# A change to a kernel

A Trainium2 kernel in raw Bass. Each change is traced through the code before it is run; then its result is given, and at the end why.

## The inputs

From the reference program:

~~~python
kernel_name = 'mk_flamingo_gated_d2_seqx_r4_d2bd43'
~~~

The reference program's inputs, by name, type and shape:

~~~text
x: float32 [128, 128, 256]
ctx_1024: float32 [128, 128, 256]
mask_BxSxS2_ik1: int32 [128, 128, 128]
g_xattn: float32 [2]
g_ffn: float32 [2]
L0_ffn_kernel: bfloat16 [256, 256]
L0_ffn_input_scale: float32 [1]
L0_ffn_kernel_scale: float32 [1]
L0_ffn_bias: bfloat16 [256]
L1_xattn_Wq: float32 [256, 256]
L1_xattn_bq: float32 [256]
L1_xattn_Wk: float32 [256, 256]
L1_xattn_bk: float32 [256]
L1_xattn_Wv: float32 [256, 256]
L1_xattn_bv: float32 [256]
L1_xattn_Wo: float32 [256, 256]
L1_xattn_bo: float32 [256]
L1_ffn_weight: float32 [256, 256]
L1_ffn_gamma: float32 [256]
L1_ffn_beta: float32 [256]
~~~

## The kernel

This version passes the check below. Parts that the changes do not touch are left out, as marked.

~~~python
from contextlib import ExitStack
import concourse.bass as bass
from concourse import mybir
FP32 = mybir.dt.float32
BF16 = mybir.dt.bfloat16
I32 = mybir.dt.int32
U32 = mybir.dt.uint32
ALU = mybir.AluOpType
ACT = mybir.ActivationFunctionType
AX = mybir.AxisListType
P = 128
D = 256
H = 16
# ... lines 14 to 16 left out
DC = D // P
# ... lines 18 to 20 left out
RING = 4
UNROLL = 2 * RING
EPS = 1e-5
SCALE = float(DH) ** -0.5
# ... lines 25 to 34 left out
def build(nc, x, ctx, mask, g_xattn, g_ffn, f8_kernel, in_scale, kernel_scale, f8_bias,
          wq, bq, wk, bk, wv, bv, wo, bo, w_tern, gamma, beta, out):
    NB = x.shape[0]
    x_d = x.rearrange("b s d -> s b d")
# ... lines 39 to 44 left out
    with stack:
        def sb(name, shape, dt):
            return stack.enter_context(nc.sbuf_tensor(name, shape, dt))
        def ps(name, shape, dt):
            return stack.enter_context(nc.psum_tensor(name, shape, dt))
        def sem(name):
            return stack.enter_context(nc.semaphore(name))
        X = sb("X", [P, NB * D], FP32)
        identf = sb("identf", [P, P], FP32)
        ident = sb("ident", [P, P], BF16)
        gate = sb("gate", [P, 4], FP32)
        scales = sb("scales", [P, 4], FP32)
        inv_sk = sb("inv_sk", [P, 1], FP32)
        f8_bias_bc = sb("f8_bias_bc", [P, D], BF16)
        f8_w = sb("f8_w", [P, DC, D], BF16)
# ... lines 60 to 68 left out
        eps_col = sb("eps_col", [P, 2], FP32)
        zeros = sb("zeros", [P, D], BF16)
        stat4 = sb("stat4", [P, NB, 2], FP32)
        rstd4 = sb("rstd4", [P, NB], FP32)
        absmax = sb("absmax", [P, NB], FP32)
        QK = [sb(f"QK{n}", [P, G, 2, HG * DH], FP32) for n in range(RING)]
        parts = [sb(f"parts{n}", [P, G * 2 * HG, BLK, DH], BF16) for n in range(2)]
        stk = [sb(f"stk{n}", [P, 2, H, P], BF16) for n in range(2)]
        rest = sb("rest", [P, 2 * D], FP32)
        V = [sb(f"V{n}", [P, H, VW], FP32) for n in range(RING)]
        probs = [sb(f"probs{n}", [P, HG, P], FP32) for n in range(2)]
        U = [t[:, :, :, :].rearrange("p g w n -> p (g w n)").rearrange("p (c t) -> p c t", c=4) for t in QK]
        UM = [parts[n // 2][:, n % 2 * 16:n % 2 * 16 + 16, :, :].rearrange("p a b d -> p (a b d)").bitcast(FP32)
              .rearrange("p (c e t) -> p c e t", c=4, e=2) for n in range(RING)]
        a_probs = [stk[0][:, n, :, :].rearrange("p h t -> p (h t)").bitcast(FP32)
                   .rearrange("p (h t) -> p h t", h=H // 2) for n in range(2)]
        spare = stk[1][:, :, :, :].rearrange("p w h t -> p (w h t)").bitcast(FP32)
        a_t, a_e = spare[:, 0:2 * D], spare[:, 2 * D:4 * D]
        a_ctx = [spare[:, (4 + n) * D:(5 + n) * D] for n in range(RING)]
        a_xn = [rest[:, n * D:(n + 1) * D] for n in range(2)]
# ... lines 89 to 95 stand in the diff
        stat = [sb(f"stat{n}", [P, 2], FP32) for n in range(RING)]
        rstd = [sb(f"rstd{n}", [P, 2], FP32) for n in range(RING)]
        stat_f = [sb(f"stat_f{n}", [P, 2], FP32) for n in range(2)]
        rstd_f = [sb(f"rstd_f{n}", [P, 2], FP32) for n in range(2)]
        nmax = sb("nmax", [P, H], FP32)
        shift = sb("shift", [P, 2 * H], BF16)
        shift_T = sb("shift_T", [2 * H, P], BF16)
        rden = sb("rden", [P, H], FP32)
        attn = sb("attn", [P, D], FP32)
        ff_xy = sb("ff_xy", [P, 2, D], BF16)
        ff_t = sb("ff_t", [P, D], FP32)
        ff_e = sb("ff_e", [P, D], FP32)
        a_y = ff_t[:, :].bitcast(BF16).rearrange("p (b n) -> p b n", b=2)
        ff_qq = sb("ff_qq", [P, 2, D], BF16)
        ff_q = [ff_qq[:, n, :] for n in range(2)]
        ff_qT2 = sb("ff_qT2", [P, 2 * DC, P], BF16)
        ff_qT = ff_qT2[:, 0:DC, :]
        heads_eo = sb("heads_eo", [P, 2], FP32)
        a_stat = sb("a_stat", [P, 2, 4, 2], FP32)
        a_rstd = sb("a_rstd", [P, 2, 4], FP32)
# ... lines 116 to 121 stand in the diff
        attn_nT = in_T[:, 0:DC, :]
        c_x = [t[:, :, :, :].rearrange("p g w n -> p (g w n)")[:, 0:D] for t in QK]
        c_q = [t[:, :, :, :].rearrange("p g w n -> p (g w n)")[:, D:2 * D] for t in QK]
        mask_t = [ff_q[n].bitcast(I32) for n in range(2)]
        mask_z = zeros[:, 0:P]
        mask_b = [f8_w[:, n // 2, n % 2 * P:(n % 2 + 1) * P] for n in range(RING)]
        mask_T = [f8_bias_bc[:, n * P:(n + 1) * P] for n in range(2)]
        mask_s = [sb(f"mask_s{n}", [P, 3], FP32) for n in range(RING)]
# ... lines 130 to 135 left out
        bank_m = ps("bank_m", [P, 512], FP32)
        bank_tb = [b[:, :].bitcast(BF16) for b in bank_t]
        bank_mb = bank_m[:, :].bitcast(BF16)
# ... lines 139 to 153 left out
        pool_own = sem("pool_own")
        vec_own = sem("vec_own")
        x_in = [sem(f"x_in{n}") for n in range(UNROLL)]
        ctx_in = [sem(f"ctx_in{n}") for n in range(RING)]
        mask_in = [sem(f"mask_in{n}") for n in range(2)]
        stats_made = sem("stats_made")
        rstd_made = sem("rstd_made")
        xn_made = sem("xn_made")
# ... lines 162 to 165 left out
        v_made = sem("v_made")
# ... lines 167 to 170 left out
        max_read = sem("max_read")
        shift_made = sem("shift_made")
        shift_Td = sem("shift_Td")
        shift_out = sem("shift_out")
        shift_in = sem("shift_in")
        scores = sem("scores")
        probs_made = sem("probs_made")
        attn_made = sem("attn_made")
        attn_out = sem("attn_out")
        attn_back = sem("attn_back")
        attn_read = sem("attn_read")
        fstats_made = sem("fstats_made")
# ... lines 183 to 188 stand in the diff
        attn_x = sem("attn_x")
        x_added = sem("x_added")
        fq_made = sem("fq_made")
        fq_T = sem("fq_T")
        fq_out = sem("fq_out")
        fy_made = sem("fy_made")
# ... lines 195 to 220 left out
        stored = [sem(f"stored{n}") for n in range(RING)]
        def head(n, which, h):
            return stk[n][:, which, h, :]
        def part(n, b, which=None):
# ... lines 225 to 231 left out
        def steps(run, lo, hi, first, last, engine, close=lambda: None):
            def outside(i):
                run(i, i % RING, lambda off: 0 <= i + off < NB)
# ... lines 235 to 237 left out
            with engine.Fori(first, last - UNROLL + 1, UNROLL) as i:
                for k in range(UNROLL):
                    run(i + k, (first + k) % RING, lambda off: True)
# ... lines 241 to 243 left out
        def steps_a(run, engine, close=lambda: None):
            def outside(i):
                run(i, i % UNROLL, lambda off: 0 <= i + off < NB)
                close()
            for i in range(A_LO, A_FIRST):
                outside(i)
            with engine.Fori(A_FIRST, A_LAST - UNROLL + 1, UNROLL) as i:
                for k in range(UNROLL):
                    run(i + k, (A_FIRST + k) % UNROLL, lambda off: True)
# ... lines 253 to 259 stand in the diff
                return X[:, b * D:(b + 1) * D]
            return X[:, bass.ds(b * D, D)]
        def xs2(b):
            if isinstance(b, int):
                return X[:, b * D:(b + 2) * D]
            return X[:, bass.ds(b * D, 2 * D)]
        def at(t, b):
            return t[:, b, :] if isinstance(b, int) else t[:, bass.ds(b, 1), :].rearrange("p o n -> p (o n)")
# ... lines 268 to 270 left out
        def _(sp):
            for tile, src in ((gate[:, 0:2], rows(g_xattn)), (gate[:, 2:4], rows(g_ffn)),
                              (scales[:, 0:1], rows(in_scale)), (scales[:, 1:2], rows(kernel_scale)),
                              (f8_bias_bc[:, :], rows(f8_bias)),
                              (f8_w[:, :, :], f8_kernel.rearrange("(c p) n -> p c n", p=P)),
# ... lines 276 to 278 left out
                sp.dma_start(tile, src).then_inc(consts_in, 16)
            for n, w in enumerate((wq, wk, wv, wo, w_tern)):
                sp.dma_start(X[:, (NB - 10 + 2 * n) * D:(NB - 8 + 2 * n) * D].rearrange("p (c n) -> p c n", c=DC),
                             w.rearrange("(c p) n -> p c n", p=P)).then_inc(weights_in, 16)
            def step_a(i, k, live):
                if live(3):
                    if live(-1):
                        sp.wait_ge(slot_used, 1)
# ... lines 287 to 294 stand in the diff
            with sp.Fori(A_FIRST, A_LAST - UNROLL + 1, UNROLL) as i:
                for k in range(UNROLL):
                    step_a(i + k, (A_FIRST + k) % UNROLL, lambda off: True)
            for i in range(A_LAST, A_HI):
                step_a(i, i % UNROLL, lambda off, i=i: 0 <= i + off < NB)
            sp.drain().then_inc(pass_ends[0], 1)
            sp.wait_ge(pass_ends[0], 5)
            def step_b(i, k, live):
                if live(4):
                    if live(2):
                        sp.wait_ge(ctx_used, 1)
                        sp.sem_inc(ctx_used, -1)
                    s = k % 2
                    sp.dma_start(ctx_t[s], at(ctx_d, i + 4)).then_inc(ctx_in[s], 16)
                    if live(2):
                        sp.wait_ge(mask_used, 1)
                        sp.sem_inc(mask_used, -1)
                    sp.dma_start(mask_t[k % 2], at(mask_d, i + 4)).then_inc(mask_in[k % 2], 16)
                if live(0):
                    sp.wait_ge(shift_out, 1)
                    sp.sem_inc(shift_out, -1)
                    sp.dma_start(stk[k % 2][SHIFT_ROW:SHIFT_ROW + 2, 0, :, :], shift_T[:, :]).then_inc(shift_in, 16)
            steps(step_b, B_LO, B_HI, B_FIRST, B_LAST, sp)
            sp.drain().then_inc(pass_ends[1], 1)
            sp.wait_ge(pass_ends[1], 5)
            def step_c(i, k, live):
                sp.wait_ge(x_done, 1)
                sp.sem_inc(x_done, -1)
                sp.dma_start(at(out_d, i), xs(i)).then_inc(stored[k], 16)
            with sp.Fori(0, NB - UNROLL + 1, UNROLL) as i:
                for k in range(UNROLL):
                    step_c(i + k, k % RING, None)
            for k in range(RING):
                sp.wait_ge(stored[k], 16 * (NB // RING))
        @block.gpsimd
        def _(pool):
            own = [0]
            def mine(ins):
                own[0] += 1
                ins.then_inc(pool_own, 1)
            def settle():
                pool.wait_ge(pool_own, own[0])
# ... lines 337 to 341 left out
            mine(nc.gpsimd.memset(ident[:, :], 0.0))
            mine(nc.gpsimd.memset(identf[:, :], 0.0))
            settle()
            for m in (ident, identf):
                nc.gpsimd.affine_select(out=m[:, :], in_=m[:, :], compare_op=ALU.not_equal, fill=1.0, base=0,
                                        pattern=[[-1, P]], channel_multiplier=1).then_inc(ident_made, 1)
            mine(nc.gpsimd.memset(eps_col[:, 0:1], EPS))
            mine(nc.gpsimd.memset(eps_col[:, 1:2], -0.5))
            mine(nc.gpsimd.memset(zeros[:, :], 0.0))
            mine(nc.gpsimd.memset(zero_col[:, :], 0.0))
            mine(nc.gpsimd.memset(sh, 0.0))
# ... lines 353 to 356 left out
            def inverse_root(dst, tmp, var):
                mine(nc.gpsimd.tensor_tensor(tmp, var, eps_col[:, 0:1], ALU.add))
                settle()
                return nc.gpsimd.tensor_tensor(dst, tmp, eps_col[:, 1:2], ALU.pow)
            def split_parts(k2, k4):
                pool.wait_ge(high_made, 1)
                pool.sem_inc(high_made, -1)
                nc.gpsimd.tensor_tensor(rest[:, :].rearrange("p (h d) -> p h d", d=DH),
                                        QK[k4][:, :, :, :].rearrange("p g w (h d) -> p (g w h) d", d=DH),
                                        part(k2, 0), ALU.subtract).then_inc(rest_made, 1)
            def split_low(k2):
                pool.wait_ge(mid_made, 1)
                pool.sem_inc(mid_made, -1)
                nc.gpsimd.tensor_tensor(part(k2, 2), rest[:, :].rearrange("p (h d) -> p h d", d=DH),
# ... lines 371 to 383 stand in the diff
                    pool.sem_inc(in_out, -1)
                    mine(nc.gpsimd.tensor_scalar(UM[s][:, :, 0, :], U[s], heads_eo[:, 0:1], 0.0, ALU.mult, ALU.add))
                    nc.gpsimd.tensor_scalar(UM[s][:, :, 1, :], U[s], heads_eo[:, 1:2], 0.0, ALU.mult, ALU.add)\
                      .then_inc(m_made, 1)
                    v_ins = nc.gpsimd.tensor_scalar(V[s][:, :, 0:DH], a_ctx[s].rearrange("p (h d) -> p h d", d=DH),
                                                    gate[:, 0:1], 0.0, ALU.mult, ALU.add)
                    if live(5):
                        mine(v_ins)
                        settle()
                        pool.sem_inc(v_made, 1)
# ... lines 394 to 418 stand in the diff
            pool.wait_ge(pass_ends[0], 5)
            def step_b(i, k, live):
                if live(-3):
                    pool.wait_ge(fstats_made, 1)
                    pool.sem_inc(fstats_made, -1)
                    s = (k + 1) % 2
                    inverse_root(rstd_f[s][:, 0:1], rstd_f[s][:, 1:2], stat_f[s][:, 1:2]).then_inc(frstd_made, 1)
                if live(3):
                    pool.wait_ge(stats_made, 1)
                    pool.sem_inc(stats_made, -1)
                    s = (k + 3) % RING
                    inverse_root(rstd[s][:, 0:1], rstd[s][:, 1:2], stat[s][:, 1:2]).then_inc(rstd_made, 1)
                if live(-4):
                    pool.wait_ge(last_normed, 1)
                    pool.sem_inc(last_normed, -1)
                    mine(nc.gpsimd.tensor_tensor(ff_t[:, :], ff_t[:, :], gamma_bc[:, :], ALU.mult))
                    settle()
                    nc.gpsimd.tensor_tensor(ff_t[:, :], ff_t[:, :], beta_bc[:, :], ALU.add).then_inc(last_scaled, 1)
                if live(2):
                    split_parts(k % 2, k % 2)
                    mine(nc.gpsimd.tensor_tensor(xs(i + 2), xs(i + 2), bo_bc[:, :], ALU.add))
# ... lines 440 to 442 left out
            nc.gpsimd.partition_all_reduce(nmax[:, 1:2], nmax[:, 0:1], P, bass.bass_isa.ReduceOp.max)\
# ... lines 444 to 446 left out
            def step_c(k):
                pool.wait_ge(c_scaled, 1)
                pool.sem_inc(c_scaled, -1)
                nc.gpsimd.tensor_tensor(c_q[k], c_q[k], beta_bc[:, :], ALU.add)\
# ... lines 451 to 455 left out
        def _(act):
            act.wait_ge(consts_in, 16 * 12)
            nc.scalar.activation(gate[:, :], gate[:, :], ACT.Tanh).then_inc(gates_made, 1)
# ... lines 459 to 465 left out
            def copy_stack(k2, g, bank=None):
                act.wait_ge(stack_T, g + 1)
                bank = g % 2 if bank is None else bank
                nc.scalar.activation(stk[k2][:, :, g * HG:(g + 1) * HG, :].rearrange("p w h t -> p w (h t)"),
                                     bank_tb[bank].rearrange("p (w n) -> p w n", w=2), ACT.Copy).then_inc(stack_out, 1)
            def exp_group(g):
                act.wait_ge(scores, g + 1)
                nc.scalar.activation(probs[g % 2][:, :, :], bank_exp[g % 2][:, :, :], ACT.Exp,
                                     scale=SCALE).then_inc(probs_made, 1)
            def copy_shift():
                act.wait_ge(shift_Td, 1)
                act.sem_inc(shift_Td, -1)
                nc.scalar.activation(shift_T[:, :], bank_xb[0][0:2 * H, 0:P], ACT.Copy).then_inc(shift_out, 1)
            def copy_attn():
                act.wait_ge(attn_made, 1)
                act.sem_inc(attn_made, -1)
                nc.scalar.activation(attn_T[:, :, :].rearrange("p g t -> p (g t)"), bank_o[:, :], ACT.Copy)\
                  .then_inc(attn_out, 1)
            def high(k2, k4):
                nc.scalar.activation(part(k2, 0), QK[k4][:, :, :, :].rearrange("p g w (h d) -> p (g w h) d", d=DH),
                                     ACT.Copy).then_inc(high_made, 1)
            def mid(k2):
                act.wait_ge(rest_made, 1)
                act.sem_inc(rest_made, -1)
                nc.scalar.activation(part(k2, 1), rest[:, :].rearrange("p (h d) -> p h d", d=DH), ACT.Copy)\
                  .then_inc(mid_made, 1)
            def exp_pair_of(n):
                act.wait_ge(scores, 1)
                act.sem_inc(scores, -1)
                nc.scalar.activation(a_probs[n], exp_pair[:, :, :, :].rearrange("p i h t -> p (i h) t"), ACT.Exp,
                                     scale=SCALE).then_inc(probs_made, 1)
            def normed(dst, b, s, n):
                return nc.scalar.activation(dst, xs(b), ACT.Identity, bias=a_shift[:, s, n:n + 1],
# ... lines 499 to 537 stand in the diff
            act.wait_ge(pass_ends[0], 5)
            def step_b(i, k, live):
                if live(2):
                    act.wait_ge(in_Td, 1)
                    act.sem_inc(in_Td, -1)
                    nc.scalar.activation(in_T[:, :, :].rearrange("p c t -> p (c t)"), bank_t[1][:, :], ACT.Copy)\
# ... lines 544 to 558 left out
                if live(-2):
                    act.wait_ge(cn_T, 1)
                    act.sem_inc(cn_T, -1)
                    nc.scalar.activation(attn_nT.rearrange("p c t -> p (c t)"), bank_m[:, 0:D],
                                         ACT.Copy).then_inc(cn_out, 1)
# ... lines 564 to 567 left out
                if live(0):
# ... lines 569 to 571 left out
                    nc.scalar.activation(mask_T[k % 2], bank_xb[1][:, 0:P], ACT.Copy).then_inc(mask_out, 1)
# ... lines 573 to 582 left out
            def step_c(i, k, live):
                if live(3):
# ... lines 585 to 587 left out
                    nc.scalar.activation(c_q[s], c_x[s], ACT.Copy, scale=col(rstd4, i + 3)).then_inc(c_scaled, 1)
                if live(0):
                    act.wait_ge(fq_T, 1)
                    act.sem_inc(fq_T, -1)
                    nc.scalar.activation(ff_qT[:, :, :].rearrange("p c t -> p (c t)"), bank_tb[0][:, 0:D], ACT.Copy)\
                      .then_inc(fq_out, 1)
            steps(step_c, -3, NB, 0, NB - UNROLL, act)
        @block.vector
        def _(vec):
            own = [0]
            def mine(ins):
                own[0] += 1
                ins.then_inc(vec_own, 1)
                return own[0]
            def settle(n=None):
                vec.wait_ge(vec_own, own[0] if n is None else n)
# ... lines 604 to 649 left out
            v.reduce_sum(nmax[:, 0:1], absw, AX.X).then_inc(tern_sum, 1)
# ... lines 651 to 664 left out
            v.tensor_tensor(wt, above, below, ALU.subtract).then_inc(tern_sum, 1)
# ... lines 666 to 674 left out
            v.tensor_tensor(alpha[:, :], alpha[:, :], gate[:, 3:4], ALU.mult).then_inc(setup_done, 1)
            hand_back()
            def normed(dst, b, mean, rs):
                return v.tensor_scalar(dst, xs(b), mean, rs, ALU.subtract, ALU.mult)
            def parts_copies(k2):
# ... lines 680 to 685 left out
                for which, same, pair in ((0, 3, 5), (1, 5, 3)):
                    todo.append((two(k2, which, pair), two(k2, which, 1)))
                    for b in range(2):
                        todo.append((part(k2, same + b, which), part(k2, 0, which)))
                return [lambda n=n: copy(*todo[n], n == 5) for n in range(6)]
            def max_group(g):
                vec.wait_ge(max_scores, g + 1)
                last = v.tensor_reduce(nmax[:, g * HG:(g + 1) * HG], bank_max[g % 2][:, :, :], axis=AX.X,
                                       op=ALU.max, negate=True)
                if g < G - 2:
                    last.then_inc(max_read, 1)
                else:
                    mine(last)
            def shift_high():
                vec.sem_inc(max_scores, -G)
                settle()
                return mine(v.tensor_copy(shift[:, 0:H], nmax[:, :]))
            def shift_low(n_hi):
                settle(n_hi)
                v.tensor_tensor(shift[:, H:2 * H], nmax[:, :], shift[:, 0:H], ALU.subtract).then_inc(shift_made, 1)
            bank_oh = bank_o[:, :].rearrange("p (h c) -> p h c", h=H)
            def attn_normed():
                return v.tensor_tensor(attn[:, :].rearrange("p (h d) -> p h d", d=DH), bank_oh[:, :, 0:DH],
# ... lines 709 to 770 stand in the diff
                                         ALU.mult))
                    settle()
                    mine(v.tensor_scalar(a_e.bitcast(U32), a_t.bitcast(U32), EXPONENT, None, ALU.bitwise_and))
                    settle()
                    v.tensor_scalar(a_e, a_e, F8_LEAST, F8_ROUND, ALU.max, ALU.mult).then_inc(grid_made, 1)
# ... lines 776 to 785 left out
            def step_b(i, k, live):
                here, nxt = k % 2, (k + 1) % 2
                s2, s3 = (k + 2) % RING, (k + 3) % RING
                view = lambda t: t.rearrange("p (g n) -> p g n", g=G)
                if live(2):
                    n_bias = mine(v.tensor_scalar(ff_e[:, :], bqk_bc[:, 0, :], mask_s[s2][:, 2:3], None, ALU.mult))
                if live(-3):
                    vec.wait_ge(y_made, 1)
                    vec.sem_inc(y_made, -1)
                    n_x = mine(v.scalar_tensor_tensor(xs(i - 3), bank_m[:, D:2 * D], gate[:, 1:2], xs(i - 3),
                                                      ALU.mult, ALU.add))
                if live(0):
                    max_group(0)
                if live(-3):
                    settle(n_x)
                    vec.sem_inc(y_read, 1)
                    n_bnf = mine(v.bn_stats(st6f[:, :], xs(i - 3)))
                if live(0):
                    max_group(1)
                if live(-3):
                    settle(n_bnf)
                    v.bn_aggr(stat_f[nxt][:, :], st6f[:, :]).then_inc(fstats_made, 1)
# ... lines 808 to 811 left out
                if live(3):
                    n_bn = mine(v.bn_stats(st6[:, :], xs(i + 3)))
# ... lines 814 to 816 left out
                if live(3):
                    settle(n_bn)
                    v.bn_aggr(stat[s3][:, :], st6[:, :]).then_inc(stats_made, 1)
                if live(-4):
# ... lines 821 to 826 left out
                    normed(ff_t[:, :], i - 4, stat_f[here][:, 0:1], rstd_f[here][:, 0:1]).then_inc(last_normed, 1)
# ... lines 828 to 850 left out
                if live(0):
                    max_group(3)
                    n_hi = shift_high()
                if live(2):
                    vec.wait_ge(v_proj, 1)
                    vec.sem_inc(v_proj, -1)
                    v.tensor_tensor(V[s2][:, :, 0:DH], bank_t[1][:, 0:D].rearrange("p (h d) -> p h d", d=DH),
                                    bv_bc[:, :].rearrange("p (h d) -> p h d", d=DH), ALU.add).then_inc(qkv_read, 1)
# ... lines 859 to 863 left out
                if live(3):
                    vec.wait_ge(rstd_made, 1)
                    vec.sem_inc(rstd_made, -1)
                    normed(xn, i + 3, stat[s3][:, 0:1], rstd[s3][:, 0:1]).then_inc(xn_made, 1)
# ... lines 868 to 872 left out
                if live(1):
                    vec.wait_ge(last_T, 1)
                    vec.sem_inc(last_T, -1)
                    v.tensor_copy(stk[nxt][:, :, (G - 1) * HG:, :].rearrange("p w h t -> p w (h t)"),
                                  bank_tb[1].rearrange("p (w n) -> p w n", w=2)).then_inc(last_out, 1)
# ... lines 878 to 885 left out
            v.tensor_reduce(nmax[:, 0:1], absmax[:, :], axis=AX.X, op=ALU.max).then_inc(scale_in, 1)
# ... lines 887 to 897 left out
            def c_step(i, k, live):
# ... lines 899 to 908 left out
                if live(-1):
                    vec.wait_ge(fy_made, 1)
                    vec.sem_inc(fy_made, -1)
                    v.scalar_tensor_tensor(xs(i - 1), bank_max[nxt][:, :, :].rearrange("p h t -> p (h t)")[:, 0:D],
                                           nmax[:, 4:5], xs(i - 1), ALU.mult, ALU.add).then_inc(x_done, 1)
# ... lines 914 to 919 left out
        def _(pe):
            pe.wait_ge(ident_made, 2)
            pe.wait_ge(weights_in, 16 * 5)
            mm = nc.tensor.matmul
# ... lines 924 to 936 left out
            mm(bank_m[:, 0:1], ones, nmax[:, 0:1], start=True, stop=True).then_inc(tern_tot, 1)
            pe.wait_ge(tern_sum, 2)
            mm(bank_m[:, 1:3], ones, nmax[:, 3:5], start=True, stop=True).then_inc(tern_tot, 1)
# ... lines 940 to 942 left out
            def max_group(k2, g, masked=None):
                if g >= 2:
                    pe.wait_ge(max_read, g - 1)
# ... lines 946 to 954 left out
            def exp_group(k2, g, masked=None):
                if g >= 2:
                    pe.wait_ge(probs_made, g - 1)
# ... lines 958 to 961 left out
                for j in range(HG):
                    h = g * HG + j
                    last = mm(bank_exp[g % 2][:, j, :], head(k2, 1, h), head(k2, 0, h),
                              start=masked is None, stop=True, skip_group_check=True)
                last.then_inc(scores, 1)
            def weigh_group(k4, g):
                pe.wait_ge(probs_made, g + 1)
                for j in range(HG):
                    h = g * HG + j
                    last = mm(bank_o[32 * j:32 * j + VW, g * P:(g + 1) * P], V[k4][:, h, :], probs[g % 2][:, j, :],
                              start=True, stop=True)
                if g == G - 1:
                    last.then_inc(attn_made, 1)
            def stack_group(k2, g, bank, copied, signal=stack_T):
                if copied:
                    pe.wait_ge(stack_out, copied)
                for w in range(2):
                    for j in range(HG):
                        n = w * HG + j
                        last = nc.tensor.transpose(
                            bank_tb[bank][:, n * P:(n + 1) * P],
                            parts[k2][:, (g * 2 + w) * HG + j, :, :].rearrange("p b d -> p (b d)"), ident[:, :])
                last.then_inc(signal, 1)
            def shift_transpose():
                pe.wait_ge(shift_made, 1)
                pe.sem_inc(shift_made, -1)
                pe.wait_ge(max_read, G - 2)
                pe.sem_inc(max_read, -(G - 2))
                nc.tensor.transpose(bank_xb[0][0:2 * H, 0:P], shift[:, :], ident[:, :]).then_inc(shift_Td, 1)
            def attn_transpose():
                pe.wait_ge(attn_out, 1)
                pe.sem_inc(attn_out, -1)
# ... lines 994 to 1005 stand in the diff
                            last = mm(max_pair[:, r % 2, 2 * c:2 * c + 2, :], U[now][32 * r:32 * r + 32, c, :],
                                      UM[now][32 * r:32 * r + 32, DC + c, :, :],
                                      start=True, stop=True, skip_group_check=True)
                        if c == DC - 1:
                            last.then_inc(max_scores, 1)
                    if before is not None:
                        for r in (hi, hi + 1):
                            last = mm(exp_pair[:, r % 2, 2 * c:2 * c + 2, :], U[before][32 * r:32 * r + 32, DC + c, :],
                                      UM[before][32 * r:32 * r + 32, c, :, :],
                                      start=False, stop=True, skip_group_check=True)
                        if c == DC - 1:
                            last.then_inc(scores, 1)
            def weigh_pair(k4, n):
                pe.wait_ge(probs_made, 1)
                pe.sem_inc(probs_made, -1)
                for c in range(DC):
                    for j in range(HG):
                        r, e = 2 * n + j // 2, j % 2
                        last = mm(bank_o[32 * j:32 * j + VW, (2 * c + n) * P:(2 * c + n + 1) * P],
                                  V[k4][:, 8 * c + 2 * r + e, :], a_probs[n][:, r % 2 * HG + 2 * c + e, :],
                                  start=True, stop=True)
# ... lines 1027 to 1043 stand in the diff
                    pe.sem_inc(xn_made, -1)
                    pe.wait_ge(ctx_in[s], 16)
                    pe.sem_inc(ctx_in[s], -16)
                    for n in range(2 * DC):
                        src = (a_xn[(k + 1) % 2], a_ctx[s])[n // DC]
# ... lines 1049 to 1090 stand in the diff
            def step_b(i, k, live):
                here, nxt, last4 = k % 2, (k + 1) % 2, (k + 3) % RING
                if live(0):
                    pe.wait_ge(last_out, 1)
                    pe.sem_inc(last_out, -1)
                if live(2):
                    s = k % 2
                    pe.wait_ge(xn_made, 1)
                    pe.sem_inc(xn_made, -1)
# ... lines 1100 to 1106 left out
                if live(0):
                    pe.wait_ge(stack_out, G - 1)
                    pe.sem_inc(stack_out, -(G - 1))
                    max_group(here, 0, mask_b[k % RING])
                    max_group(here, 1, mask_b[k % RING])
                if live(-2):
                    attn_transpose()
# ... lines 1114 to 1181 left out
                if live(-1):
                    weigh_group(last4, 3)
                    pe.sem_inc(probs_made, -G)
# ... lines 1185 to 1187 left out
            def step_c(k):
# ... lines 1189 to 1194 left out
                pe.wait_ge(fq_out, 1)
                pe.sem_inc(fq_out, -1)
# ... lines 1197 to 1199 left out
                last.then_inc(fy_made, 1)
# ... lines 1201 to 1222 left out
~~~

## The check

Each version is built for the chip and then run in the instruction-level simulator with its race detector on. The run must end, and the outputs must be finite and agree with the reference within bounds. A version can fail by a data race, a semaphore race, a deadlock, NaN or inf, wrong values, a read of memory that it has not written, or a refusal by the build. The simulator fills memory that was never written with NaN and refuses most reads of bytes that still belong to an earlier tile.

## Change 1, to the kernel above

~~~diff
--- before.py
+++ after.py
@@ -89,7 +89,7 @@
         probs_b = [t[:, :, :].rearrange("p h t -> p (h t)").bitcast(BF16) for t in probs]
         sh = probs_b[0][:, 0:4 * P]
         ones_b = probs_b[0][:, 4 * P:5 * P]
-        sh_T = probs_b[1][:, 0:4 * P]
+        sh_T = [probs_b[1][:, n * 4 * P:(n + 1) * 4 * P] for n in range(2)]
         attn_T = sb("attn_T", [P, G, P], FP32)
         st6 = sb("st6", [P, 6], FP32)
         st6f = sb("st6f", [P, 6], FP32)
@@ -116,6 +116,7 @@
         a_shift = sb("a_shift", [P, 2, 4], FP32)
         a_var = sb("a_var", [P, 4], FP32)
         zero_col = sb("zero_col", [P, 1], FP32)
+        a_nmax = sb("a_nmax", [P, 2, H], FP32)
         xn = ff_xy[:, :, :].rearrange("p c n -> p (c n)").bitcast(FP32)
         ctx_t = [QK[2][:, :, :, :].rearrange("p g w n -> p (g w n)")[:, n * D:(n + 1) * D] for n in range(2)]
         in_T = QK[3][:, :, :, :].rearrange("p g w n -> p g (w n)")
@@ -183,6 +184,8 @@
         frstd_made = sem("frstd_made")
         grid_made = sem("grid_made")
         norm_made = sem("norm_made")
+        stats_read = sem("stats_read")
+        y_used = sem("y_used")
         fx_made = sem("fx_made")
         m_made = sem("m_made")
         y_out = sem("y_out")
@@ -253,7 +256,7 @@
                 close()
             for i in range(A_LAST, A_HI):
                 outside(i)
-        A_LO, A_HI, A_FIRST, A_LAST = -6, NB + 5, 6, 6 + (NB - 12) // UNROLL * UNROLL
+        A_LO, A_HI, A_FIRST, A_LAST = -7, NB + 7, 8, 8 + (NB - 16) // UNROLL * UNROLL
         B_LO, B_HI, B_FIRST, B_LAST = -4, NB + 4, 4, 4 + (NB - 8) // UNROLL * UNROLL
         def xs(b):
             if isinstance(b, int):
@@ -287,8 +290,8 @@
                         sp.sem_inc(slot_used, -1)
                     s = (k + 3) % RING
                     sp.dma_start(a_ctx[s], at(ctx_d, i + 3)).then_inc(ctx_in[s], 16)
-                if live(6):
-                    sp.dma_start(xs(i + 6), at(x_d, i + 6)).then_inc(x_in[(k + 6) % UNROLL], 16)
+                if live(7):
+                    sp.dma_start(xs(i + 7), at(x_d, i + 7)).then_inc(x_in[(k + 7) % UNROLL], 16)
             for i in range(A_LO, A_FIRST):
                 step_a(i, i % UNROLL, lambda off, i=i: 0 <= i + off < NB)
             sp.wait_ge(tern_made, 1)
@@ -371,13 +374,28 @@
                                         part(k2, 1), ALU.subtract).then_inc(low_made, 1)
             def step_a(i, k, live):
                 odd = k % 2 == 1
-                if odd and live(-5):
+                if not odd and live(-6):
                     pool.wait_ge(grid_made, 1)
                     pool.sem_inc(grid_made, -1)
                     mine(nc.gpsimd.tensor_tensor(a_t, a_t, a_e, ALU.add))
                     settle()
                     nc.gpsimd.tensor_tensor(ff_qq[:, :, :].rearrange("p b n -> p (b n)"), a_t, a_e, ALU.subtract)\
                       .then_inc(fq_made, 1)
+                if odd and (live(3) or live(-5)):
+                    s = k // 2 % 2
+                    pool.wait_ge(stats_made, 1)
+                    pool.sem_inc(stats_made, -1)
+                    mine(nc.gpsimd.tensor_tensor(a_var[:, :], a_stat[:, s, :, 1],
+                                                 eps_col[:, 0:1].broadcast_to([P, 4]), ALU.add))
+                    mine(nc.gpsimd.tensor_tensor(a_shift[:, s, :], zero_col[:, 0:1].broadcast_to([P, 4]),
+                                                 a_stat[:, s, :, 0], ALU.subtract))
+                    settle()
+                    pool.sem_inc(stats_read, 1)
+                    mine(nc.gpsimd.tensor_tensor(a_rstd[:, s, :], a_var[:, :],
+                                                 eps_col[:, 1:2].broadcast_to([P, 4]), ALU.pow))
+                    settle()
+                    nc.gpsimd.tensor_tensor(a_shift[:, s, :], a_shift[:, s, :], a_rstd[:, s, :], ALU.mult)\
+                      .then_inc(norm_made, 1)
                 if live(1):
                     s = (k + 1) % RING
                     pool.wait_ge(in_out, 1)
@@ -394,25 +412,11 @@
                         pool.sem_inc(slot_used, 1)
                     else:
                         v_ins.then_inc(v_made, 1)
-                if live(-2):
+                if live(-3):
                     pool.wait_ge(attn_x, 1)
                     pool.sem_inc(attn_x, -1)
                     pool.sem_inc(attn_read, 1)
-                    nc.gpsimd.tensor_tensor(xs(i - 2), xs(i - 2), attn[:, :], ALU.add).then_inc(x_added, 1)
-                if odd and (live(3) or live(-3)):
-                    s = k // 2 % 2
-                    pool.wait_ge(stats_made, 1)
-                    pool.sem_inc(stats_made, -1)
-                    mine(nc.gpsimd.tensor_tensor(a_var[:, :], a_stat[:, s, :, 1],
-                                                 eps_col[:, 0:1].broadcast_to([P, 4]), ALU.add))
-                    mine(nc.gpsimd.tensor_tensor(a_shift[:, s, :], zero_col[:, 0:1].broadcast_to([P, 4]),
-                                                 a_stat[:, s, :, 0], ALU.subtract))
-                    settle()
-                    mine(nc.gpsimd.tensor_tensor(a_rstd[:, s, :], a_var[:, :],
-                                                 eps_col[:, 1:2].broadcast_to([P, 4]), ALU.pow))
-                    settle()
-                    nc.gpsimd.tensor_tensor(a_shift[:, s, :], a_shift[:, s, :], a_rstd[:, s, :], ALU.mult)\
-                      .then_inc(norm_made, 1)
+                    nc.gpsimd.tensor_tensor(xs(i - 3), xs(i - 3), attn[:, :], ALU.add).then_inc(x_added, 1)
             hand_back()
             steps_a(step_a, pool, hand_back)
             pool.drain().then_inc(pass_ends[0], 1)
@@ -499,39 +503,42 @@
                                             scale=a_rstd[:, s, n:n + 1])
             def step_a(i, k, live):
                 odd = k % 2 == 1
-                if live(-1):
-                    act.wait_ge(shift_Td, 1)
-                    act.sem_inc(shift_Td, -1)
-                    nc.scalar.activation(sh_T, bank_tb[1][:, 0:4 * P], ACT.Copy).then_inc(shift_out, 1)
+                if live(-2):
+                    exp_pair_of(1)
                 if live(1):
                     act.wait_ge(in_Td, 1)
                     act.sem_inc(in_Td, -1)
                     nc.scalar.activation(U[(k + 1) % RING].rearrange("p c t -> p (c t)"), bank_t[0][:, :], ACT.Copy)\
                       .then_inc(in_out, 1)
                 if live(-1):
-                    exp_pair_of(1)
+                    act.wait_ge(shift_Td, 1)
+                    act.sem_inc(shift_Td, -1)
+                    nc.scalar.activation(sh_T[(k + 1) % 2], bank_tb[1][:, 0:4 * P], ACT.Copy).then_inc(shift_out, 1)
+                if odd and live(-7):
+                    if live(-9):
+                        act.wait_ge(y_used, 1)
+                        act.sem_inc(y_used, -1)
+                    act.wait_ge(fy_made, 1)
+                    act.sem_inc(fy_made, -1)
+                    nc.scalar.activation(a_y.rearrange("p b n -> p (b n)"), bank_m[:, :], ACT.Copy,
+                                         scale=scales[:, 3:4]).then_inc(y_out, 1)
+                if odd and (live(3) or live(-5)):
+                    act.wait_ge(norm_made, 1)
+                    act.sem_inc(norm_made, -1)
                 if odd and live(-5):
+                    normed(ff_xy[:, 0, :], i - 5, k // 2 % 2, 0)
+                    normed(ff_xy[:, 1, :], i - 4, k // 2 % 2, 1).then_inc(fx_made, 1)
+                if not odd and live(2):
+                    for n in range(2):
+                        normed(a_xn[n], i + 2 + n, (k // 2 + 1) % 2, 2 + n).then_inc(xn_made, 1)
+                if live(-2):
+                    exp_pair_of(0)
+                if not odd and live(-6):
                     act.wait_ge(fq_T, 1)
                     act.sem_inc(fq_T, -1)
                     nc.scalar.activation(ff_qT2[:, :, :].rearrange("p c t -> p (c t)"), bank_tb[1][:, 4 * P:8 * P],
                                          ACT.Copy, scale=F8_UP).then_inc(fq_out, 1)
-                if not odd and (live(2) or live(-4)):
-                    act.wait_ge(norm_made, 1)
-                    act.sem_inc(norm_made, -1)
-                s = (k // 2 + 1) % 2
-                if live(2):
-                    normed(a_xn[k % 2], i + 2, s, 2 + k % 2).then_inc(xn_made, 1)
-                if not odd and live(-4):
-                    normed(ff_xy[:, 0, :], i - 4, s, 0)
-                    normed(ff_xy[:, 1, :], i - 3, s, 1).then_inc(fx_made, 1)
-                if live(-1):
-                    exp_pair_of(0)
-                if odd and live(-5):
-                    act.wait_ge(fy_made, 1)
-                    act.sem_inc(fy_made, -1)
-                    nc.scalar.activation(a_y.rearrange("p b n -> p (b n)"), bank_m[:, :], ACT.Copy,
-                                         scale=scales[:, 3:4]).then_inc(y_out, 1)
-                if live(-1):
+                if live(-2):
                     copy_attn()
             steps_a(step_a, act)
             act.drain().then_inc(pass_ends[0], 1)
@@ -709,62 +716,67 @@
                                        rden[:, :].rearrange("p (h o) -> p h o", o=1).broadcast_to([P, H, DH]),
                                        ALU.mult)
             sh_v = sh.rearrange("p (b i r) -> p i b r", b=4, i=4)
-            def max_pair_of(n):
+            def max_pair_of(n, k2):
                 vec.wait_ge(max_scores, 1)
                 vec.sem_inc(max_scores, -1)
-                return v.tensor_reduce(nmax[:, n * H // 2:(n + 1) * H // 2],
+                return v.tensor_reduce(a_nmax[:, k2, n * H // 2:(n + 1) * H // 2],
                                        max_pair[:, :, :, :].rearrange("p i h t -> p (i h) t"), axis=AX.X,
                                        op=ALU.max, negate=True)
             def step_a(i, k, live):
                 odd = k % 2 == 1
-                s = k // 2 % 2
-                if live(0):
-                    max_pair_of(0).then_inc(max_read, 1)
-                if live(-2):
+                s, n = (k + 1) // 2 % 2, (k + 1) % 2
+                if live(0):
+                    max_pair_of(0, k % 2).then_inc(max_read, 1)
+                if live(-3):
                     vec.wait_ge(attn_back, 1)
                     vec.sem_inc(attn_back, -1)
                     n_rden = mine(v.reciprocal(rden[:, :], bank_oh[:, :, DH]))
-                if live(4):
-                    vec.wait_ge(x_in[(k + 4) % UNROLL], 16)
-                    vec.sem_inc(x_in[(k + 4) % UNROLL], -16)
-                    n_bn = mine(v.bn_stats(st6[:, :], xs(i + 4)))
-                if live(-2):
+                if live(5):
+                    vec.wait_ge(x_in[(k + 5) % UNROLL], 16)
+                    vec.sem_inc(x_in[(k + 5) % UNROLL], -16)
+                    n_bn = mine(v.bn_stats(st6[:, :], xs(i + 5)))
+                if live(-3):
                     settle(n_rden)
                     attn_normed().then_inc(attn_x, 1)
-                if live(4):
+                if odd and (live(5) or live(-3)) and (live(1) or live(-7)):
+                    vec.wait_ge(stats_read, 1)
+                    vec.sem_inc(stats_read, -1)
+                if live(5):
                     settle(n_bn)
-                    mine(v.bn_aggr(a_stat[:, s, 2 + k % 2, :], st6[:, :]))
-                if not odd and live(-6):
+                    mine(v.bn_aggr(a_stat[:, s, 2 + n, :], st6[:, :]))
+                if live(0):
+                    n_max = mine(max_pair_of(1, k % 2))
+                    settle(n_max)
+                    vec.sem_inc(max_read, 1)
+                    n_hi = mine(v.tensor_copy(sh_v[:, :, :, 0], a_nmax[:, k % 2, :].rearrange("p (i b) -> p i b", i=4)))
+                if not odd and live(-8):
                     vec.wait_ge(y_out, 1)
                     vec.sem_inc(y_out, -1)
                     n_y = mine(v.tensor_tensor(a_y, a_y, f8_bias_bc[:, :].rearrange("p (b n) -> p b n", b=1)
                                                .broadcast_to([P, 2, D]), ALU.add))
-                    settle(n_y)
-                    mine(v.scalar_tensor_tensor(xs2(i - 6), a_y.rearrange("p b n -> p (b n)"), gate[:, 2:3],
-                                                xs2(i - 6), ALU.mult, ALU.add))
-                if live(0):
-                    n_max = mine(max_pair_of(1))
-                    settle(n_max)
-                    n_hi = mine(v.tensor_copy(sh_v[:, :, :, 0], nmax[:, :].rearrange("p (i b) -> p i b", i=4)))
-                if live(-2):
+                if live(-3):
                     vec.wait_ge(x_added, 1)
                     vec.sem_inc(x_added, -1)
-                    n_bn = mine(v.bn_stats(st6f[:, :], xs(i - 2)))
+                    n_bn = mine(v.bn_stats(st6f[:, :], xs(i - 3)))
+                if not odd and live(-8):
+                    settle(n_y)
+                    v.scalar_tensor_tensor(xs2(i - 8), a_y.rearrange("p b n -> p (b n)"), gate[:, 2:3],
+                                           xs2(i - 8), ALU.mult, ALU.add).then_inc(y_used, 1)
                 if live(0):
                     settle(n_hi)
-                    v.tensor_tensor(sh_v[:, :, :, 1], nmax[:, :].rearrange("p (i b) -> p i b", i=4),
+                    v.tensor_tensor(sh_v[:, :, :, 1], a_nmax[:, k % 2, :].rearrange("p (i b) -> p i b", i=4),
                                     sh_v[:, :, :, 0], ALU.subtract).then_inc(shift_made, 1)
-                if live(-2):
+                if live(-3):
                     settle(n_bn)
-                    last = v.bn_aggr(a_stat[:, s, k % 2, :], st6f[:, :])
+                    last = v.bn_aggr(a_stat[:, s, n, :], st6f[:, :])
                     if odd:
+                        mine(last)
+                    else:
                         last.then_inc(stats_made, 1)
-                    else:
-                        mine(last)
-                elif odd and live(4):
+                elif not odd and live(5):
                     settle()
                     vec.sem_inc(stats_made, 1)
-                if not odd and live(-4):
+                if odd and live(-5):
                     vec.wait_ge(fx_made, 1)
                     vec.sem_inc(fx_made, -1)
                     mine(v.tensor_scalar(a_t, ff_xy[:, :, :].rearrange("p b n -> p (b n)"), scales[:, 2:3], None,
@@ -994,12 +1006,12 @@
                 for g in range(G):
                     last = nc.tensor.transpose(bank_o[:, g * P:(g + 1) * P], attn_T[:, g, :], identf[:, :])
                 last.then_inc(attn_back, 1)
-            def fill(n, now, before):
+            def fill(n, now, before, ring):
                 lo, hi = 2 * n, 2 * (1 - n)
                 if before is not None:
                     for r in (hi, hi + 1):
                         mm(exp_pair[:, r % 2, :, :], ones_b[32 * r:32 * r + 32, :],
-                           sh_T[32 * r:32 * r + 32, :], start=True, stop=False, skip_group_check=True)
+                           sh_T[ring][32 * r:32 * r + 32, :], start=True, stop=False, skip_group_check=True)
                 for c in range(DC):
                     if now is not None:
                         for r in (lo, lo + 1):
@@ -1027,17 +1039,15 @@
                 return last
             def step_a(i, k, live):
                 odd = k % 2 == 1
-                now, last4 = k % RING, (k + 3) % RING
+                now = k % RING if live(0) else None
+                before = (k + 2) % RING if live(-2) else None
                 if live(0):
                     pe.wait_ge(m_made, 1)
                     pe.sem_inc(m_made, -1)
                 if live(-1):
-                    pe.wait_ge(shift_made, 1)
-                    pe.sem_inc(shift_made, -1)
-                    for b in range(4):
-                        last = nc.tensor.transpose(bank_tb[1][:, b * P:(b + 1) * P], sh[:, b * P:(b + 1) * P],
-                                                   ident[:, :])
-                    last.then_inc(shift_Td, 1)
+                    pe.wait_ge(max_read, 1)
+                    pe.sem_inc(max_read, -1)
+                fill(0, now, before, k % 2)
                 if live(1):
                     s = (k + 1) % RING
                     pe.wait_ge(xn_made, 1)
@@ -1049,42 +1059,49 @@
                         last = nc.tensor.transpose(bank_t[0][:, n * P:(n + 1) * P],
                                                    src[:, (n % DC) * P:(n % DC + 1) * P], identf[:, :])
                     last.then_inc(in_Td, 1)
+                if odd and live(-7):
+                    pe.wait_ge(fq_out, 1)
+                    pe.sem_inc(fq_out, -1)
+                if live(-1):
+                    pe.wait_ge(shift_made, 1)
+                    pe.sem_inc(shift_made, -1)
+                    for b in range(4):
+                        last = nc.tensor.transpose(bank_tb[1][:, b * P:(b + 1) * P], sh[:, b * P:(b + 1) * P],
+                                                   ident[:, :])
+                    last.then_inc(shift_Td, 1)
+                if odd and live(-7):
+                    for b in range(2):
+                        for c in range(DC):
+                            last = mm(bank_m[:, b * D:(b + 1) * D], ff_qT2[:, DC * b + c, :], f8_w[:, c, :],
+                                      start=c == 0, stop=c == DC - 1)
+                    last.then_inc(fy_made, 1)
+                if live(-3):
+                    attn_transpose()
+                if live(0):
+                    pe.wait_ge(max_read, 1)
+                    pe.sem_inc(max_read, -1)
+                if live(-2):
+                    pe.wait_ge(probs_made, 1)
+                fill(1, now, before, k % 2)
                 if live(-1):
                     pe.wait_ge(shift_out, 1)
                     pe.sem_inc(shift_out, -1)
-                fill(0, now if live(0) else None, last4 if live(-1) else None)
+                if live(-3):
+                    pe.wait_ge(attn_read, 1)
+                    pe.sem_inc(attn_read, -1)
                 if live(-2):
-                    attn_transpose()
-                if odd and live(-5):
+                    pe.wait_ge(v_made, 1)
+                    pe.sem_inc(v_made, -1)
+                    weigh_pair((k + 2) % RING, 1)
+                if not odd and live(-6):
                     pe.wait_ge(fq_made, 1)
                     pe.sem_inc(fq_made, -1)
                     for n in range(2 * DC):
                         last = nc.tensor.transpose(bank_tb[1][:, (4 + n) * P:(5 + n) * P],
                                                    ff_qq[:, n // DC, n % DC * P:(n % DC + 1) * P], ident[:, :])
                     last.then_inc(fq_T, 1)
-                if live(0):
-                    pe.wait_ge(max_read, 1)
-                    pe.sem_inc(max_read, -1)
-                if live(-1):
-                    pe.wait_ge(probs_made, 1)
-                fill(1, now if live(0) else None, last4 if live(-1) else None)
                 if live(-2):
-                    pe.wait_ge(attn_read, 1)
-                    pe.sem_inc(attn_read, -1)
-                if live(-1):
-                    pe.wait_ge(v_made, 1)
-                    pe.sem_inc(v_made, -1)
-                    weigh_pair(last4, 1)
-                if odd and live(-5):
-                    pe.wait_ge(fq_out, 1)
-                    pe.sem_inc(fq_out, -1)
-                    for b in range(2):
-                        for c in range(DC):
-                            last = mm(bank_m[:, b * D:(b + 1) * D], ff_qT2[:, DC * b + c, :], f8_w[:, c, :],
-                                      start=c == 0, stop=c == DC - 1)
-                    last.then_inc(fy_made, 1)
-                if live(-1):
-                    weigh_pair(last4, 0).then_inc(attn_made, 1)
+                    weigh_pair((k + 2) % RING, 0).then_inc(attn_made, 1)
             steps_a(step_a, pe)
             pe.drain().then_inc(pass_ends[0], 1)
             pe.wait_ge(pass_ends[0], 5)
~~~

### Trace

1. The hunks in order.
 - `sh_T` becomes two halves of `probs_b[1]`.
 - `a_nmax` [P, 2, H] fp32 is new, 128 bytes per partition.
 - The semaphores `stats_read` and `y_used` are new.
 - Pass A runs over -7..NB+6, with the loop starting at 8.
 - SP loads x item i+7.
 - Pool: grid work moves to even steps (-6), the statistics block moves ahead of `in_out`, and the attention add works on i-3.
 - ACT: exps at -2, shift copy at -1 into `sh_T[(k+1)%2]`, the y copy at odd -7, both `a_xn` on even steps, fq copy at even -6.
 - Vector: attention at -3, bn at +5, y at even -8, and the maxima in `a_nmax`.
 - PE: `fill` takes a ring index, `before` is item i-2, and max_read is waited twice per item.

2. Size of `sh_T`. H=16 in G=4 groups gives HG=4, so `probs[1]` holds 512 fp32, which is 1024 bf16 = 8P. The halves 0:4P and 4P:8P fit exactly. `ones_b` and `sh` are in `probs_b[0]`. The growth is only `a_nmax`.

3. Does `fill` read the right half? Item j is transposed at step j+1, where ACT writes `sh_T[(j+2)%2]`. PE reads it at step j+2 through `k % 2`, the same half, after waiting `shift_out` in step j+1. ACT rewrites that half at step j+3, after a `shift_Td` that PE raises behind the fills of step j+2. The PSUM page has matmuls completing in program order, so the half is free. Closed.

4. `sh` and the maxima. Vector writes `sh` for item i after `max_pair_of(1, k % 2)`, whose `max_scores` comes from `fill(1)` of PE step i. The transposes of `sh` for item i-1 stand before that fill on PE. The copy into `sh` follows `settle(n_max)` and the low part follows `settle(n_hi)`. `a_nmax` is written by both halves before either is read.

5. Can the two `max_read` increments be confused? Increment A follows max half 0, and PE takes it before `fill(1)`. Increment B follows `settle(n_max)`, which needs that `fill(1)`, and PE takes it at step i+1 under `live(-1)` before `fill(0)`. They alternate strictly: 0,1,0,1,0. At i=0 no B is due, and at i=NB the last B is consumed. Pass B starts at 0.

6. PSUM bank `bank_tb[1]`. At an even step the fq transposes write 4P:8P after PE has waited `shift_out`, so ACT is no longer reading 0:4P. At the next odd step `pe.wait_ge(fq_out, 1)` stands before the `sh` transposes. Item (i+1)-7 = i-6, so the liveness agrees. `bank_m` is rewritten two steps later, after an `fq_out` that ACT raises behind its y copy, in the tail too (fq copy at NB+2 behind the y copy at NB+1). `exp_pair`: `fill(1)` waits `probs_made`, and the next `fill(0)` is behind `weigh_pair(0)`, which waits the second exp. `bank_o` is protected by `attn_out` before the transposes and `attn_read` before the weighing.

7. Statistics slots. Vector uses s=(k+1)//2%2. At k=3,4 this gives 0,0 with n=0,1. Pool at k=5 uses 5//2%2=0. ACT at k=6 uses (3+1)%2=0. At the wrap, k=7 gives 0 and k=0 gives 0, and Pool at k=1 gives 0. First trips: item 0 at i=-5, item 1 at -4, Pool at -3, `a_xn` at -2, PE transpose at -1. The items at Pool odd i are i+3, i+4, i-5 and i-4, as ACT's `normed` lines expect.

8. `stats_read`. Vector at odd i overwrites the slot of the batch begun at i-4, which held items i+1 and i-7: exactly the condition `(live(1) or live(-7))`. The first wait is at i=-1, for the batch of -5, read by Pool at -3. Pool raises it after the settle behind both reads. Pool may already have raised it for the batch of i-2, making 2. Could the wait be met by the wrong one? Both come from Pool in order; the nth wait needs only n increments, and the first always belongs to the older batch. Ordering is sound, though it rests on the detector accepting counted producer increments.

9. `a_shift` and `a_rstd` are now written earlier in Pool's step. At odd i the last readers are ACT steps i-4 and i-3. Pool step i-1 waited `in_out` from ACT step i-1, after both. Tail: at NB+1 the last reader is ACT NB-3, covered by `in_out` of NB-2. At NB+3 it is ACT NB-1, covered by `grid_made` at Pool step NB through `fx_made`. Closed.

10. `a_xn` is written in pairs at even i for items i+2 and i+3. PE reads half 0 at i+1 and half 1 at i+2. ACT step i+2 waits `in_Td`, which follows the read of half 1, before it writes either. The two `xn_made` counts are consumed one per step.

11. The y chain. ACT writes `a_y` at odd i for items i-7, i-6; Vector uses it at i+1 as i-8, i-7 after `y_out`, with `settle(n_y)` before the add into X. ACT at i+2 waits `y_used` when `live(-9)`, the same pair. Increments are NB/2 and waits NB/2-1; one is left over and nothing shown waits on it later. The last add is at i=NB+6, inside the range. `ff_qq`, `a_t` and `ff_xy` rewrites follow ACT's `fq_T` wait of the even step before.

12. `V`, `U`, `UM`: item i+1 takes the slot of item i-3, last read by PE at step i-1. The refill follows `in_Td` of step i, behind those reads. The v_made count is larger by one but ordered. `a_ctx` keeps its `slot_used` pairing.

13. `x_in`: item i+7 shares a semaphore with item i-1. SP first waited `slot_used` for item i-1, which follows Vector's decrement by the statistics chain. Up to i=0 the items 0..7 use eight different semaphores. Before `tern_made` SP now loads up to item 14, where it was 11. Weights begin at NB-10, so NB of at least 25 keeps them apart. NB is `x.shape[0]`, 128 here, but the setup scratch is in left-out lines, so this point stays open.

14. Deadlock, middle odd step i. PE `fill(0)` needs `m_made` from Pool i-1; ACT exp(1) follows; `in_Td` needs `xn_made` of ACT i-1. The `sh` transposes need Vector i-1 and ACT's fq copy at i-1. ACT's y copy needs fy of this PE step, and `norm_made` needs Pool's first block and Vector i-1. `fill(1)` needs max_read A and exp(1). `attn_read` needs Pool after `in_out` and Vector's `attn_x`, which comes before Vector waits for `max_scores` of `fill(1)`. Even step: fq_made needs `grid_made` of Vector i-1, and `attn_made` follows the fq transposes. No cycle. Loop bounds: i runs 8..NB-9 at most, so +7 and -8 (-9 on odd i) are all in range.

15. Weighing. No fault is found in the printed lines. The riskiest new access is the reuse of a_stat, closed by `vec.wait_ge(stats_read, 1)` with matching liveness; next is the doubled `sh_T`, closed by `shift_out` in the preceding step. What remains is the early x loads against unseen setup storage, and strictness on the `stats_read` count. The forecast is that it passes.

Verdict before the run: it passes the check (chance of passing: 80 in 100).

### Result

The version passed the check. It also gave the right result on a Trainium2 chip.

## Why change 1 passed

A near version failed with a data race:

~~~text
RaceCondition: Single-core race (core 0)
WRITE(a_stat) without proper synchronization with prior op READ(a_stat) which is Pool instruction #20, but this WRITE is only synchronized with Pool instructions through #9.
Prior Instruction I-680 :  PL TensorTensor out=[dt.float32@a_var_set:[[4, 128], [1, 4]]] in=[dt.float32@a_stat_set+1:[[16, 128], [2, 4]], dt.float32@eps_col_set:[[2, 128], [0, 4]]] op=AluOpType.add  update:S[pool_own]++1
Current Instruction I-3329 : DVE BNStatsAggregate wait:S[vec_own]>=1 out=[dt.float32@a_stat_set+4:[[16, 128], [1, 2]]] in=[dt.float32@st6_set:[[6, 128], [1, 6]]]  update:S[vec_own]++1
~~~

From that version to this one (the hunks that bear on the fault; 5 others are left out):

~~~diff
--- before.py
+++ after.py
@@ -184,4 +185,6 @@
         grid_made = sem("grid_made")
         norm_made = sem("norm_made")
+        stats_read = sem("stats_read")
+        y_used = sem("y_used")
         fx_made = sem("fx_made")
         m_made = sem("m_made")
@@ -388,4 +391,5 @@
                                                  a_stat[:, s, :, 0], ALU.subtract))
                     settle()
+                    pool.sem_inc(stats_read, 1)
                     mine(nc.gpsimd.tensor_tensor(a_rstd[:, s, :], a_var[:, :],
                                                  eps_col[:, 1:2].broadcast_to([P, 4]), ALU.pow))
@@ -732,12 +739,15 @@
                     settle(n_rden)
                     attn_normed().then_inc(attn_x, 1)
+                if odd and (live(5) or live(-3)) and (live(1) or live(-7)):
+                    vec.wait_ge(stats_read, 1)
+                    vec.sem_inc(stats_read, -1)
                 if live(5):
                     settle(n_bn)
                     mine(v.bn_aggr(a_stat[:, s, 2 + n, :], st6[:, :]))
                 if live(0):
-                    n_max = mine(max_pair_of(1))
+                    n_max = mine(max_pair_of(1, k % 2))
                     settle(n_max)
                     vec.sem_inc(max_read, 1)
-                    n_hi = mine(v.tensor_copy(sh_v[:, :, :, 0], nmax[:, :].rearrange("p (i b) -> p i b", i=4)))
+                    n_hi = mine(v.tensor_copy(sh_v[:, :, :, 0], a_nmax[:, k % 2, :].rearrange("p (i b) -> p i b", i=4)))
                 if not odd and live(-8):
                     vec.wait_ge(y_out, 1)
~~~

The easiest place to break is the reuse of `a_stat`. Vector fills a half over two steps, Pool reads it at the next odd step, and Vector overwrites it four steps after it began.

The near version had no Pool-to-Vector wait there. Its message gives a Vector write at `a_stat_set+4` (half 0, entry 2) against Pool's `a_var` add reading `a_stat_set+1`. This is likely the first reuse. Pool at i=-3 has k=5 and s=0. Vector at i=-1 has k=7, s=0 and n=0, so it writes entry 2. At i=-1 neither `live(0)` nor `live(-3)` holds, so no `max_scores` or `attn_back` wait carries Pool's progress to Vector.

In the passing version Pool runs `settle()` after both reads and then `pool.sem_inc(stats_read, 1)`. Vector runs `vec.wait_ge(stats_read, 1)` before the write. Its guard `(live(1) or live(-7))` is Pool's `(live(3) or live(-5))` two steps earlier, so the first wait at i=-1 meets the increment of i=-3. A later increment can only add to the count, because Pool raises them in order.

The deciding rule is the message's: a write must be synchronized with the prior read. The architecture page agrees that engines order each other only through semaphores. The near version on a chip: not run.

The trace in hindsight. The forecast was right. Step 8 decided it: it named the half begun at i-4, the first wait at i=-1, Pool's read at -3 and the settle before the increment. That is the pair of accesses that fits the near version's message.

Step 4 left out the next item's write to the maxima while the low part may still read them; `a_nmax[:, k % 2, :]` separates the two.

The result settles the doubt in step 8 about a count that can reach 2, and, for the tested NB, the doubt in step 13 about x loads up to item 14 before `tern_made`. Step 13 rested on left-out lines, and the size in step 2 took HG from them.

To carry over. When a change shifts the steps of a double-buffered statistics tile between engines, check the first reuse in the prologue, where the waits that order it in the middle of the loop may not be live, and match the guard of the wait to the guard of the increment.
